# A change to a kernel

A Trainium2 kernel in Tile. Each change is traced through the code before it is run; then its result is given, and at the end why.

## The inputs

The reference program's inputs, by name, type and shape:

~~~text
x: float32 [16, 128, 256]
ctx_1024: float32 [16, 128, 128]
fside_BxSx2_0: float32 [16, 128, 2]
mask_BxS2_bf1: bool [16, 128]
L0_xattn_Wq: float32 [256, 256]
L0_xattn_Wkv: float32 [128, 512]
L0_xattn_Wout: float32 [256, 256]
L0_xattn_bout: float32 [256]
L0_ffn_Wq: float32 [256, 512]
L0_ffn_keys: float32 [4, 128, 2, 64]
L0_ffn_e_down: float32 [2048, 256]
L0_ffn_e_up: float32 [2048, 256]
L1_xattn_Wq: float32 [256, 2048]
L1_xattn_Wk: float32 [128, 1024]
L1_xattn_Wv: float32 [128, 1024]
L1_xattn_Wo: float32 [2048, 256]
L1_ffn_Wr: float32 [256, 7]
L1_ffn_br: float32 [7]
L1_ffn_gate_bias: float32 [7]
L1_ffn_Wup: float32 [7, 256, 256]
L1_ffn_bup: float32 [7, 256]
L1_ffn_Wgate: float32 [7, 256, 256]
L1_ffn_bgate: float32 [7, 256]
L1_ffn_Wdown: float32 [7, 256, 256]
L1_ffn_bdown: float32 [7, 256]
L1_ffn_Wsu: float32 [256, 256]
L1_ffn_bsu: float32 [256]
L1_ffn_Wsg: float32 [256, 256]
L1_ffn_bsg: float32 [256]
L1_ffn_Wsd: float32 [256, 256]
L1_ffn_bsd: float32 [256]
L2_xattn_Wq: float32 [256, 256]
L2_xattn_bq: float32 [256]
L2_xattn_Wk: float32 [128, 256]
L2_xattn_bk: float32 [256]
L2_xattn_Wv: float32 [128, 256]
L2_xattn_bv: float32 [256]
L2_xattn_Wkv_dca: float32 [128, 512]
L2_xattn_bkv_dca: float32 [512]
L2_xattn_qn_w: float32 [16]
L2_xattn_qn_b: float32 [16]
L2_xattn_kn_w: float32 [16]
L2_xattn_kn_b: float32 [16]
L2_xattn_kn_dca_w: float32 [16]
L2_xattn_kn_dca_b: float32 [16]
L2_xattn_Wo: float32 [256, 256]
L2_xattn_bo: float32 [256]
L2_ffn_w1: float32 [682, 256]
L2_ffn_w3: float32 [682, 256]
L2_ffn_w2: float32 [256, 682]
L3_xattn_Wq: float32 [256, 2048]
L3_xattn_Wk: float32 [128, 2048]
L3_xattn_Wv: float32 [128, 2048]
L3_xattn_Wo: float32 [2048, 256]
L3_xattn_gq: float32 [128]
L3_xattn_gk: float32 [128]
L3_ffn_gate_w: float32 [1024, 256]
L3_ffn_up_w: float32 [1024, 256]
L3_ffn_down_w: float32 [256, 1024]
~~~

## The kernel

This version passes the check below. Parts that the changes do not touch are left out, as marked.

~~~python
from contextlib import ExitStack
import concourse.bass as bass
import concourse.tile as tile
from concourse import mybir
from concourse._compat import with_exitstack
from concourse.masks import make_identity
F32 = mybir.dt.float32
U32 = mybir.dt.uint32
U8 = mybir.dt.uint8
AF = mybir.ActivationFunctionType
ALU = mybir.AluOpType
AX = mybir.AxisListType
PSUM = bass.MemoryType.PSUM
P = 128
D = 256
B = 16
# ... lines 17 to 21 left out
ROWS = {}
# ... lines 23 to 30 left out
NALL = ROWS["bkv_main"][0]
def bc(ap, axis, n):
    u = ap.unsqueeze(axis)
    shape = list(u.shape)
    shape[axis] = n
    return u.to_broadcast(shape)
class Net:
    def __init__(self, ctx, tc, a, out, nb):
        self.ctx, self.tc, self.nc, self.a, self.out, self.nb = ctx, tc, tc.nc, a, out, nb
        self.turn = 0
    def evac(self, out, in_, eng=None):
        if eng is None:
            eng = "v" if self.turn % 2 else "s"
            self.turn += 1
        if eng == "v":
            self.nc.vector.tensor_copy(out, in_)
        else:
            self.nc.scalar.copy(out, in_)
    def setup(self):
        nc, tc, ctx, a = self.nc, self.tc, self.ctx, self.a
        self.cpool = cp = ctx.enter_context(tc.tile_pool(name="const", bufs=1))
        self.wpool = ctx.enter_context(tc.tile_pool(name="weights", bufs=1))
        self.x = [cp.tile([P, D], F32, tag=f"x{b}", name=f"x{b}") for b in range(self.nb)]
        nc.sync.dma_start(out=self.x[0], in_=a["x"][0])
        self.rows = cp.tile([P, NALL], F32, tag="rows", name="rows")
        nc.scalar.dma_start(out=self.rows, in_=a["rows"][0:NALL].partition_broadcast(P))
        for b in range(1, self.nb):
# ... lines 58 to 65 stand in the diff
        self.mask16 = self.consts[:, 4:8]
        self.iota8 = self.consts[:, 8:16]
        self.ident = cp.tile([P, P], F32, tag="ident", name="ident")
        make_identity(nc, self.ident)
        self.eps5 = cp.tile([P, 1], F32, tag="eps5", name="eps5")
        nc.gpsimd.memset(self.eps5, 1e-5)
        self.mhalf = cp.tile([P, 1], F32, tag="mhalf", name="mhalf")
        nc.gpsimd.memset(self.mhalf, -0.5)
        self.eps6 = cp.tile([P, 1], F32, tag="eps6", name="eps6")
        nc.gpsimd.memset(self.eps6, 1e-6)
        self.ones = cp.tile([P, P], F32, tag="ones", name="ones")
        nc.gpsimd.memset(self.ones, 1.0)
    def row(self, name):
        at, w = ROWS[name]
        return self.rows[:, at : at + w]
    def load(self, pool, name, tag):
        src = self.a[name]
        n = src.shape[1]
        t = pool.tile([P, n], F32, tag=tag, name=f"w_{name}")
        step = 2048
        for i, at in enumerate(range(0, n, step)):
            end = min(n, at + step)
            self.nc.sync.dma_start(out=t[:, at:end], in_=src[:, at:end])
        return t
    def rsqrt_pool(self, out, var, n):
        self.nc.gpsimd.tensor_tensor(out, var, self.eps5.to_broadcast([P, n]), ALU.add)
        self.nc.gpsimd.tensor_tensor(out, out, self.mhalf.to_broadcast([P, n]), ALU.pow)
    def ln(self, pool, bs, tag="xn", rsqrt=None):
# ... lines 94 to 97 left out
        for i, b in enumerate(bs):
            nc.vector.bn_stats(out=st[:, i, :], in_=self.x[b])
            nc.vector.bn_aggr(out=mv[:, i, :], in_=st[:, i, :])
        rs = pool.tile([P, n], F32, tag="ln_rs", name=f"rs{bs[0]}")
        if rsqrt:
            rsqrt(rs, mv[:, :, 1], n)
        else:
            sd = pool.tile([P, n], F32, tag="ln_sd", name=f"sd{bs[0]}")
            nc.scalar.activation(sd, mv[:, :, 1], AF.Sqrt, bias=self.eps5)
            nc.vector.reciprocal(rs, sd)
        xn = pool.tile([P, n, D], F32, tag=tag, name=f"xn{bs[0]}")
        for i, b in enumerate(bs):
            nc.vector.tensor_scalar(
                xn[:, i, :], self.x[b], mv[:, i, 0:1], rs[:, i : i + 1], ALU.subtract, ALU.mult
            )
        return xn
    def lnT(self, pool, psum, bs, ptag="tr", rsqrt=None):
        nc = self.nc
        xn = self.ln(pool, bs, rsqrt=rsqrt)
        n = len(bs)
        xT = pool.tile([P, 2, n * P], F32, tag="xnT", name=f"xnT{bs[0]}")
        for c in range(2):
            ps = psum.tile([P, 512], F32, tag=ptag, name=f"pxT{bs[0]}_{c}")
            for i in range(n):
                nc.tensor.transpose(
                    ps[:, i * P : (i + 1) * P], xn[:, i, c * P : (c + 1) * P], self.ident
                )
            self.evac(xT[:, c, :], ps[:, : n * P])
        return xn, xT
    def groups(self, n):
        return [list(range(at, min(at + n, self.nb))) for at in range(0, self.nb, n)]
    def transposes(self, psum, src, n, name, tag="tr"):
        ps = psum.tile([P, n, P], F32, tag=tag, name=name)
        for i in range(n):
            self.nc.tensor.transpose(ps[:, i, :], src(i), self.ident)
        return ps
    def rope_tables(self):
        nc = self.nc
        n = B * 4
        with self.tc.tile_pool(name="rope", bufs=1) as pool:
            self.cosT = self.cpool.tile([P, B, 4, 2], F32, tag="cosT", name="cosT")
            self.sinT = self.cpool.tile([P, B, 4, 2], F32, tag="sinT", name="sinT")
            pos = pool.tile([P, B, 2], F32, tag="pos", name="pos")
            nc.sync.dma_start(out=pos, in_=self.a["pos"])
            ang = pool.tile([P, B, 2, 2], F32, tag="ang", name="ang")
# ... lines 143 to 145 left out
            for shift, is_cos in ((TWO_PI / 4, True), (0.0, False)):
# ... lines 147 to 149 left out
                nc.vector.tensor_scalar(k, t, 1.0 / TWO_PI, MAGIC, ALU.mult, ALU.add)
                nc.vector.tensor_scalar(k, k, MAGIC, None, ALU.subtract)
                nc.vector.scalar_tensor_tensor(t, k, -TWO_PI_HI, t, ALU.mult, ALU.add)
                nc.vector.scalar_tensor_tensor(t, k, -TWO_PI_LO, t, ALU.mult, ALU.add)
# ... lines 154 to 156 left out
                s3 = s.rearrange("p (b q) -> p b q", b=B)
# ... lines 158 to 163 left out
    def l0_attn(self, w):
        nc, tc = self.nc, self.tc
        Wq = [w[:, s * 512 : (s + 1) * 512].rearrange("p (k n) -> p k n", k=2) for s in range(2)]
        Wk = [w[:, 1024 + s * D : 1024 + (s + 1) * D] for s in range(2)]
        Wv = w[:, 1536:1792]
        Wo = w[:, 1792:2304].rearrange("p (c n) -> p c n", c=2)
        with ExitStack() as es:
            op = es.enter_context(tc.tile_pool(name="l0o", bufs=1))
            xp = es.enter_context(tc.tile_pool(name="l0x", bufs=2))
            sp = es.enter_context(tc.tile_pool(name="l0s", bufs=2))
            ep = es.enter_context(tc.tile_pool(name="l0e", bufs=3))
            mm = es.enter_context(tc.tile_pool(name="l0mm", bufs=2, space=PSUM))
            sc = es.enter_context(tc.tile_pool(name="l0sc", bufs=1, space=PSUM))
            od = es.enter_context(tc.tile_pool(name="l0od", bufs=2, space=PSUM))
# ... lines 178 to 180 left out
            self.ones_of = c0[:, 6:262].rearrange("p (g r) -> p g r", g=8)
            self.spread = c0[:, 262:518].rearrange("p (c n) -> p c n", c=2)
            self.less = op.tile([P, 2, P], F32, tag="less", name="less")
            nc.gpsimd.tensor_tensor(self.less, bc(c0[:, 0:2], 2, P), bc(self.ones, 1, 2), ALU.mult)
# ... lines 185 to 187 left out
            groups = self.groups(4)
            parts = {}
            def rotate(gi, xT):
                qT, kT = self.l0_rotate(xp, sp, mm, groups[gi], xT, Wq, Wk)
                for i, b in enumerate(groups[gi]):
                    tok = slice(i * P, (i + 1) * P)
# ... lines 194 to 199 left out
            for b in range(self.nb):
                nxt = None
                if b + 1 < self.nb:
                    if b % 4 == 1 and b // 4 + 1 < len(groups):
                        ahead = self.lnT(xp, mm, groups[b // 4 + 1], ptag="mm")[1]
# ... lines 205 to 217 left out
    def l0_rotate(self, xp, sp, mm, bs, xT, Wq, Wk):
# ... lines 219 to 223 left out
            ps = mm.tile([P, 512], F32, tag="mm", name=f"pt{g}_{k}")
# ... lines 225 to 231 left out
        cT = self.ctxT[:, g : g + len(bs), :].rearrange("p b t -> p (b t)")
        qT = xp.tile([P, 2, n], F32, tag="qT", name=f"qT{g}")
        kT = xp.tile([P, 2, n], F32, tag="kT", name=f"kT{g}")
        for c in range(2):
            cols = slice(c * P, (c + 1) * P)
# ... lines 237 to 239 left out
                    ps = mm.tile([P, 512], F32, tag="mm", name=f"p{name}{g}_{c}_{s}")
# ... lines 241 to 250 left out
    def l0_blocks(self, sp, b, qT, kT):
# ... lines 252 to 258 left out
        now["mx"] = sp.tile([P, 32], F32, tag="mx", name=f"mx{b}")
        return now
    def l0_maxima(self, sp, sc, b, c, now):
        nc = self.nc
        S = sc.tile([P, 4, 4, P], F32, tag="s", name=f"S{b}_{c}")
        for j in range(4):
            rows = slice(32 * j, 32 * j + 32)
            nc.tensor.matmul(S[:, j], now["qT"][rows, c, :], now["kbd"][rows, c], start=True, stop=True)
        mx = now["mx"].rearrange("p (g i) -> p g i", i=4)
# ... lines 268 to 274 left out
        nc.gpsimd.tensor_copy(wide, bc(now["mx"], 1, 4))
        ps = mm.tile([P, P], F32, tag="mm", name=f"pmx{b}")
# ... lines 277 to 280 left out
    def l0_values(self, mm, b, now, vpad, Wv):
        nc = self.nc
        pv = mm.tile([P, 8, 4, 8], F32, tag="mm", name=f"pv{b}")
# ... lines 284 to 287 left out
    def l0_terms(self, ep, sc, b, c, now):
# ... lines 289 to 291 left out
        for j in range(4):
            rows = slice(32 * j, 32 * j + 32)
# ... lines 294 to 296 left out
        for j in range(4):
            rows = slice(32 * j, 32 * j + 32)
            nc.tensor.matmul(flat(T[:, j]), self.less[rows, c, :], flat(now["mxbd"][rows]), start=False, stop=True)
        E = ep.tile([P, 4, 4, P], F32, tag="E", name=f"E{b}_{c}")
# ... lines 301 to 303 left out
    def l0_heads(self, od, b, c, now, vpad):
# ... lines 305 to 307 left out
        o, E = now["o"], now["E"]
# ... lines 309 to 321 left out
    def l0_out(self, sp, mm, b, now, Wo):
        nc = self.nc
        o = now["o"]
        rs = sp.tile([P, P], F32, tag="rs", name=f"rs{b}")
        nc.vector.reciprocal(rs, o[:, 2, :])
        pr = mm.tile([P, 2, P], F32, tag="mm", name=f"pr{b}")
# ... lines 328 to 331 left out
        oT = sp.tile([P, 2, P], F32, tag="oT", name=f"oT{b}")
        nc.vector.tensor_tensor(oT, o[:, 0:2, :], rw, ALU.mult)
        nc.gpsimd.tensor_tensor(self.x[b], self.x[b], self.row("bout0"), ALU.add)
        py = mm.tile([P, D], F32, tag="mm", name=f"py{b}")
# ... lines 336 to 338 left out
    def project(self, sp, tr, mm, b, o, Wo, bias):
        nc = self.nc
        pT = self.transposes(tr, lambda i: o[:, i * P : (i + 1) * P], 2, f"poT{b}")
        oT = sp.tile([P, 2, P], F32, tag="oT", name=f"oT{b}")
        nc.scalar.copy(oT, pT)
        nc.gpsimd.tensor_tensor(self.x[b], self.x[b], self.row(bias), ALU.add)
        py = mm.tile([P, D], F32, tag="mm", name=f"py{b}")
        for c in range(2):
            nc.tensor.matmul(py, oT[:, c, :], Wo[:, c, :], start=c == 0, stop=c == 1)
        nc.vector.tensor_tensor(self.x[b], py, self.x[b], ALU.add)
    def l0_ffn(self, w):
        nc, tc = self.nc, self.tc
        Wq = w[:, 0:1024].rearrange("p (c n) -> p c n", c=2)
        kb = w[:, 1024:2048].rearrange("p (h k) -> p h k", h=4)
        down = w[:, 2048:6144].rearrange("p (c e) -> p c e", c=2)
        up = w[:, 6144:10240].rearrange("p (a n) -> p a n", a=16)
        with ExitStack() as es:
            xp = es.enter_context(tc.tile_pool(name="f0x", bufs=2))
            sp = es.enter_context(tc.tile_pool(name="f0s", bufs=2))
            gp = es.enter_context(tc.tile_pool(name="f0g", bufs=8))
            hp = es.enter_context(tc.tile_pool(name="f0h", bufs=8))
            mm = es.enter_context(tc.tile_pool(name="f0mm", bufs=4, space=PSUM))
            rp = es.enter_context(tc.tile_pool(name="f0rp", bufs=3, space=PSUM))
            yp = es.enter_context(tc.tile_pool(name="f0yp", bufs=1, space=PSUM))
# ... lines 363 to 371 left out
                ps = mm.tile([P, 4, P], F32, tag="mm", name=f"fq{b}")
# ... lines 373 to 377 left out
                qT = sp.tile([P, 4, P], F32, tag="qT", name=f"fqT{b}")
# ... lines 379 to 382 left out
                ps = mm.tile([P, 4, P], F32, tag="mm", name=f"fh{b}_{q}")
# ... lines 384 to 407 left out
                        py = yp.tile([P, D], F32, tag="py", name=f"fy{b}")
# ... lines 409 to 414 left out
        for hp in range(2):
            ps = mm.tile([P, 512], F32, tag="mm", name=f"fs{b}_{hp}")
# ... lines 417 to 480 left out
        Wq = w[:, 0:4096].rearrange("p (c n) -> p c n", c=2)
        Wk = w[:, 4096:5120]
        Wv = w[:, 5120:6144]
        Wo = w[:, 6144:10240].rearrange("p (h n) -> p h n", h=16)
        scale = 1.0 / 128.0**0.5
# ... lines 486 to 507 left out
                kT = xp.tile([P, 8, n], F32, tag="kT", name=f"kT{bs[0]}")
                for h in range(8):
                    ps = mm.tile([P, 512], F32, tag="mm", name=f"pk{bs[0]}_{h}")
                    nc.tensor.matmul(ps[:, :n], Wk[:, h * P : (h + 1) * P], cT, start=True, stop=True)
                    self.evac(kT[:, h, :], ps[:, :n])
                qT = xp.tile([P, 16, n], F32, tag="qT", name=f"qT{bs[0]}", bufs=1)
                for h in range(16):
                    ps = mm.tile([P, 512], F32, tag="mm", name=f"pq{bs[0]}_{h}")
# ... lines 516 to 524 left out
                        ps = mm.tile([P, 512], F32, tag="mm", name=f"pv{b}_{s}")
# ... lines 526 to 529 left out
                    py = pop.tile([P, D], F32, tag="py", name=f"py{b}")
                    for grp in range(4):
                        S = mm.tile([P, 4, P], F32, tag="mm", name=f"S{b}_{grp}")
# ... lines 533 to 535 left out
                        E = sp.tile([P, 4, P], F32, tag="E", name=f"E{b}_{grp}")
                        nc.vector.tensor_tensor(E, S, bc(mb[:, b, :], 1, 4), ALU.add)
                        mx = sp.tile([P, 4], F32, tag="mx", name=f"mx{b}_{grp}")
                        nc.vector.tensor_reduce(mx, E, AX.X, ALU.max)
                        nc.vector.tensor_scalar(mx, mx, -BIG / 10, -scale, ALU.max, ALU.mult)
                        rs = sp.tile([P, 4], F32, tag="rs", name=f"rs{b}_{grp}")
# ... lines 542 to 551 left out
    def attend(self, sp, tr, pvp, py, b, grp, E, v, share, Wo):
        nc = self.nc
        pT = self.transposes(tr, lambda i: E[:, i, :], 4, f"pT{b}_{grp}")
        eT = sp.tile([P, 4, P], F32, tag="eT", name=f"eT{b}_{grp}")
        nc.vector.tensor_copy(eT, pT)
        po = pvp.tile([P, 4, P], F32, tag="po", name=f"po{b}_{grp}")
        for j in range(0, 4, share):
            nc.tensor.matmul(
                po[:, j : j + share, :].rearrange("p h q -> p (h q)"),
                v(4 * grp + j),
                eT[:, j : j + share, :].rearrange("p h q -> p (h q)"),
                start=True,
                stop=True,
            )
        oT = sp.tile([P, 4, P], F32, tag="oT", name=f"oT{b}_{grp}")
        self.evac(oT, po)
        for j in range(4):
            h = 4 * grp + j
            nc.tensor.matmul(py, oT[:, j, :], Wo[:, h, :], start=h == 0, stop=h == 15)
    def l1_ffn(self, w):
        nc, tc = self.nc, self.tc
        W = w[:, 0:12288].rearrange("p (e m c n) -> p e m c n", e=8, m=3, c=2)
# ... lines 574 to 576 left out
        with ExitStack() as es:
            op = es.enter_context(tc.tile_pool(name="f1o", bufs=1))
            xp = es.enter_context(tc.tile_pool(name="f1x", bufs=2))
            sp = es.enter_context(tc.tile_pool(name="f1s", bufs=2))
            tr = es.enter_context(tc.tile_pool(name="f1tr", bufs=2, space=PSUM))
# ... lines 582 to 584 left out
            groups = self.groups(4)
            ahead = self.lnT(xp, tr, groups[0])
            for gi, bs in enumerate(groups):
                _, xT = ahead
                if gi + 1 < len(groups):
                    ahead = self.lnT(xp, tr, groups[gi + 1])
                nb, n = len(bs), len(bs) * P
                probs = self.route(sp, mm, bs, xT, Wr)
                pT = tr.tile([8, 4, P], F32, tag="tr", name=f"prT{bs[0]}")
# ... lines 594 to 598 left out
                    ps = mm.tile([P, 512], F32, tag="mm", name=f"pbd{b}")
# ... lines 600 to 604 left out
                        ps = mm.tile([P, 512], F32, tag="mm", name=f"pu{bs[0]}_{e}_{m}")
# ... lines 606 to 612 left out
                        ps = mm.tile([P, 512], F32, tag="mm", name=f"pg{bs[0]}_{e}_{m}")
# ... lines 614 to 621 left out
                            ps = mm.tile([P, 2, D], F32, tag="mm", name=f"pd{b}_{e}")
# ... lines 623 to 630 left out
    def route(self, sp, mm, bs, xT, Wr):
        nc = self.nc
        g0, nb = bs[0], len(bs)
        small = lambda tag, dt=F32: sp.tile([P, nb, 8], dt, tag=tag, name=f"{tag}{g0}")
        ps = mm.tile([P, 4, 8], F32, tag="mm", name=f"pr{g0}")
# ... lines 636 to 669 left out
    def l2_attn(self, w):
        nc, tc = self.nc, self.tc
        Wq = w[:, 0:512].rearrange("p (c n) -> p c n", c=2)
        Wm = w[:, 512:1024]
        Wd = w[:, 1024:1536]
        Wo = w[:, 1536:2048].rearrange("p (c n) -> p c n", c=2)
        with ExitStack() as es:
            op = es.enter_context(tc.tile_pool(name="l2o", bufs=1))
            xp = es.enter_context(tc.tile_pool(name="l2x", bufs=2))
            sp = es.enter_context(tc.tile_pool(name="l2s", bufs=3))
            mm = es.enter_context(tc.tile_pool(name="l2mm", bufs=3, space=PSUM))
            tr = es.enter_context(tc.tile_pool(name="l2tr", bufs=3, space=PSUM))
            pvp = es.enter_context(tc.tile_pool(name="l2pv", bufs=2, space=PSUM))
# ... lines 683 to 690 left out
            ):
                for name, part in ((main, slice(0, 112)), (dca, slice(112, P))):
                    at, width = ROWS[name]
# ... lines 694 to 698 left out
            groups = self.groups(2)
            ahead = self.lnT(xp, tr, groups[0])
            for gi, bs in enumerate(groups):
                _, xT = ahead
                if gi + 1 < len(groups):
                    ahead = self.lnT(xp, tr, groups[gi + 1])
                nb = len(bs)
                qk = xp.tile([P, nb, 2, 16, 16], F32, tag="qk", name=f"qk{bs[0]}")
                v = xp.tile([P, nb, D], F32, tag="v", name=f"v{bs[0]}")
                for i, b in enumerate(bs):
                    pq = mm.tile([P, 512], F32, tag="mm", name=f"pq{b}")
# ... lines 710 to 716 left out
                    pk = mm.tile([P, 512], F32, tag="mm", name=f"pk{b}")
# ... lines 718 to 726 left out
    def norm_heads(self, sp, bs, qk, nw, nbi):
        nc = self.nc
        nb = len(bs)
# ... lines 730 to 735 left out
        sq = sp.tile([P, n, 16], F32, tag="nsq", name=f"nsq{bs[0]}", bufs=1)
# ... lines 737 to 739 left out
        nc.scalar.activation(r, r, AF.Sqrt, bias=self.eps6, scale=1.0 / 16)
# ... lines 741 to 745 left out
    def l2_batch(self, sp, mm, tr, pvp, b, qk, v, Wo):
        nc = self.nc
        qkf = qk.rearrange("p t h d -> p (t h d)")
        ps = self.transposes(tr, lambda i: qkf[:, i * P : (i + 1) * P], 4, f"pqkT{b}")
        qT = sp.tile([P, 2, P], F32, tag="qT", name=f"qT{b}", bufs=2)
        nc.scalar.copy(qT, ps[:, 0:2, :])
        kbd = sp.tile([P, 2, 4, P], F32, tag="kbd", name=f"kbd{b}", bufs=2)
        for c in range(2):
            nc.vector.tensor_tensor(kbd[:, c], bc(ps[:, 2 + c, :], 1, 4), bc(self.mask16, 2, P), ALU.mult)
        po = pvp.tile([P, 16, 16], F32, tag="po", name=f"po{b}")
        sets = (slice(0, 112), slice(112, P))
        for grp in range(4):
            c, j = grp // 2, grp % 2
            rows = slice(64 * j, 64 * j + 64)
            S = mm.tile([P, 4, P], F32, tag="mm", name=f"S{b}_{grp}")
            nc.tensor.matmul(
                S.rearrange("p h k -> p (h k)"),
                qT[rows, c, :],
                kbd[rows, c].rearrange("p h k -> p (h k)"),
# ... lines 765 to 767 left out
            mx = sp.tile([P, 2, 4], F32, tag="mx", name=f"mx{b}_{grp}")
            E = sp.tile([P, 4, P], F32, tag="E", name=f"E{b}_{grp}")
            for s, keys in enumerate(sets):
                nc.vector.tensor_reduce(mx[:, s, :], S[:, :, keys], AX.X, ALU.max)
            for s, keys in enumerate(sets):
                nc.vector.tensor_tensor(
                    E[:, :, keys], S[:, :, keys], bc(mx[:, s, :], 2, keys.stop - keys.start), ALU.subtract
                )
            nc.scalar.activation(E, E, AF.Exp, scale=0.25)
            rs = sp.tile([P, 2, 4], F32, tag="rs", name=f"rs{b}_{grp}")
            for s, keys in enumerate(sets):
                nc.vector.tensor_reduce(rs[:, s, :], E[:, :, keys], AX.X, ALU.add)
            nc.vector.reciprocal(rs, rs)
            for s, keys in enumerate(sets):
                nc.gpsimd.tensor_tensor(
                    E[:, :, keys], E[:, :, keys], bc(rs[:, s, :], 2, keys.stop - keys.start), ALU.mult
                )
            pT = self.transposes(tr, lambda i: E[:, i, :], 4, f"pT{b}_{grp}")
            eT = sp.tile([P, 4, P], F32, tag="eT", name=f"eT{b}_{grp}")
            nc.scalar.copy(eT, pT)
            for i in range(4):
                h = 4 * grp + i
                nc.tensor.matmul(po[:, h, :], eT[:, i, :], v[:, h * 16 : (h + 1) * 16], start=True, stop=True)
        o = sp.tile([P, D], F32, tag="o", name=f"o{b}")
        nc.scalar.copy(o, po.rearrange("p h d -> p (h d)"))
        self.project(sp, tr, mm, b, o, Wo, "bo2")
    def ternary(self, pool, psum, w, cols, parts, count):
        nc = self.nc
        n = len(cols)
        ab = pool.tile([P, n], F32, tag="ab", name=f"ab{cols[0][0]}")
        nc.gpsimd.memset(ab, 0.0)
        for i, ((at, end), p) in enumerate(zip(cols, parts)):
            nc.vector.tensor_reduce(ab[:p, i : i + 1], w[:p, at:end], AX.X, ALU.add, apply_absolute_value=True)
        tot = pool.tile([P, 1], F32, tag="tot", name=f"tot{cols[0][0]}")
        nc.vector.tensor_reduce(tot, ab, AX.X, ALU.add)
        ps = psum.tile([P, 512], F32, tag="mm", name=f"ptot{cols[0][0]}")
        nc.tensor.matmul(ps[:, 0:1], self.ones, tot, start=True, stop=True)
        s = pool.tile([P, 3], F32, tag="s", name=f"s{cols[0][0]}")
# ... lines 806 to 808 left out
        for i, ((at, end), p) in enumerate(zip(cols, parts)):
            W = w[:p, at:end]
            hi = pool.tile([P, end - at], F32, tag="hi", name=f"hi{at}")[:p]
            lo = pool.tile([P, end - at], F32, tag="lo", name=f"lo{at}")[:p]
            nc.vector.tensor_scalar(hi, W, s[:p, 1:2], s[:p, 0:1], ALU.is_gt, ALU.mult)
            nc.vector.tensor_scalar(lo, W, s[:p, 2:3], s[:p, 0:1], ALU.is_lt, ALU.mult)
            nc.vector.tensor_tensor(hi, hi, lo, ALU.subtract)
            nc.vector.tensor_tensor(hi, hi, W, ALU.subtract)
            nc.vector.tensor_tensor(W, W, hi, ALU.add)
    def l2_ffn(self, w):
# ... lines 819 to 821 left out
        chunks = [(at, min(P, H - at)) for at in range(0, H, P)]
        NC = len(chunks)
        with ExitStack() as es:
            xp = es.enter_context(tc.tile_pool(name="f2x", bufs=2))
            sp = es.enter_context(tc.tile_pool(name="f2s", bufs=2))
            tr = es.enter_context(tc.tile_pool(name="f2tr", bufs=2, space=PSUM))
            mm = es.enter_context(tc.tile_pool(name="f2mm", bufs=6, space=PSUM))
            groups = self.groups(4)
            ahead = self.lnT(xp, tr, groups[0])
            self.ternary(sp, mm, w, [(0, 2 * H)], [P], H * D)
            self.ternary(sp, mm, w, [(2 * H, 4 * H)], [P], H * D)
            o2 = 4 * H
            self.ternary(
                sp, mm, w, [(o2, o2 + 5 * D), (o2 + 5 * D, o2 + 6 * D)], [P, chunks[-1][1]], H * D
# ... lines 836 to 838 left out
            W2 = w[:, o2 : o2 + 6 * D].rearrange("p (k n) -> p k n", k=6)
            for gi, bs in enumerate(groups):
                _, xT = ahead
                if gi + 1 < len(groups):
                    ahead = self.lnT(xp, tr, groups[gi + 1])
                n = len(bs) * P
                gT = xp.tile([P, NC, n], F32, tag="gT", name=f"gT{bs[0]}")
                for k, (at, m) in enumerate(chunks):
                    p1 = mm.tile([P, 512], F32, tag="mm", name=f"p1_{bs[0]}_{k}")
                    p3 = mm.tile([P, 512], F32, tag="mm", name=f"p3_{bs[0]}_{k}")
                    for ps, Wx in ((p1, W1), (p3, W3)):
                        for c in range(2):
                            nc.tensor.matmul(
                                ps[:m, :n], Wx[:, c, at : at + m], xT[:, c, :], start=c == 0, stop=c == 1
                            )
                    nc.scalar.activation(gT[:m, k, :], p1[:m, :n], AF.Silu)
                    nc.vector.tensor_tensor(gT[:m, k, :], p3[:m, :n], gT[:m, k, :], ALU.mult)
                for i, b in enumerate(bs):
                    py = mm.tile([P, 512], F32, tag="mm", name=f"py{b}")
                    for k, (at, m) in enumerate(chunks):
                        nc.tensor.matmul(
                            py[:, :D], gT[:m, k, i * P : (i + 1) * P], W2[:m, k, :], start=k == 0, stop=k == NC - 1
                        )
                    nc.vector.tensor_tensor(self.x[b], py[:, :D], self.x[b], ALU.add)
    def l3_attn(self, w):
# ... lines 864 to 961 stand in the diff
        t3 = t.rearrange("p (k j) -> p k j", j=32)
        sc = pool.tile([P, nblk], F32, tag=f"{tag}sc", name=f"{tag}sc")
        nc.vector.tensor_reduce(sc, t3, AX.X, ALU.max, apply_absolute_value=True)
        nc.vector.tensor_scalar(sc, sc, 1.0 / 448.0, 1e-30, ALU.mult, ALU.max)
        rc = pool.tile([P, nblk], F32, tag=f"{tag}rc", name=f"{tag}rc")
        nc.vector.reciprocal(rc, sc)
        nc.vector.tensor_tensor(t3, t3, bc(rc, 2, 32), ALU.mult)
        m = pool.tile([P, n], F32, tag=f"{tag}m", name=f"{tag}m")
        nc.vector.tensor_scalar(m.bitcast(U32), t.bitcast(U32), 0x7F800000, None, ALU.bitwise_and)
        nc.vector.tensor_scalar(m, m, 2.0**-6, 1.5 * 2.0**20, ALU.max, ALU.mult)
        nc.vector.tensor_tensor(t, t, m, ALU.add)
        nc.vector.tensor_tensor(t, t, m, ALU.subtract)
        nc.gpsimd.tensor_tensor(t3, t3, bc(sc, 2, 32), ALU.mult)
    def l3_ffn(self, w):
        nc, tc = self.nc, self.tc
        with ExitStack() as es:
            op = es.enter_context(tc.tile_pool(name="f3o", bufs=1))
            xp = es.enter_context(tc.tile_pool(name="f3x", bufs=2))
            sp = es.enter_context(tc.tile_pool(name="f3s", bufs=2))
            tr = es.enter_context(tc.tile_pool(name="f3tr", bufs=3, space=PSUM))
            mm = es.enter_context(tc.tile_pool(name="f3mm", bufs=4, space=PSUM))
            W = [op.tile([P, 2, 1024], F32, tag=f"W{m}", name=f"W{m}") for m in range(2)]
            W.append(op.tile([P, 8, D], F32, tag="W2", name="W2"))
            for m in range(3):
                for q in range(2):
                    cols = w[:, m * 2048 + q * 1024 : m * 2048 + (q + 1) * 1024]
                    self.quantize(sp, cols, 32, "h")
                for r in range(0, 16, 4):
                    ps = self.transposes(
                        tr, lambda j: w[:, m * 2048 + (r + j) * P : m * 2048 + (r + j + 1) * P], 4, f"pW{m}_{r}"
                    )
                    if m < 2:
                        out = W[m][:, :, (r // 2) * P : (r // 2 + 2) * P].rearrange("p c (o k) -> p o c k", o=2)
                        self.evac(out, ps.rearrange("p (o c) k -> p o c k", o=2))
                    else:
                        o, k = r // 8, r % 8
                        self.evac(W[2][:, k : k + 4, o * P : (o + 1) * P], ps)
            for bs in self.groups(4):
                xn = self.ln(xp, bs)
                for i, b in enumerate(bs):
                    xq = xn[:, i, :]
                    self.quantize(sp, xq, 8, "x")
                    ps = self.transposes(tr, lambda j: xq[:, j * P : (j + 1) * P], 2, f"pxq{b}")
                    xT = sp.tile([P, 2, P], F32, tag="xT", name=f"xqT{b}")
                    nc.scalar.copy(xT, ps)
                    h = sp.tile([P, 1024], F32, tag="h", name=f"h{b}")
                    for s in range(2):
                        cols = slice(s * 512, (s + 1) * 512)
                        pg = mm.tile([P, 512], F32, tag="mm", name=f"pg{b}_{s}")
                        pu = mm.tile([P, 512], F32, tag="mm", name=f"pu{b}_{s}")
                        for ps, m in ((pg, 0), (pu, 1)):
                            for c in range(2):
                                nc.tensor.matmul(ps, xT[:, c, :], W[m][:, c, cols], start=c == 0, stop=c == 1)
                        nc.scalar.activation(h[:, cols], pg, AF.Silu)
                        nc.vector.tensor_tensor(h[:, cols], pu, h[:, cols], ALU.mult)
                    self.quantize(sp, h, 32, "h")
                    hT = sp.tile([P, 8, P], F32, tag="hT", name=f"hT{b}")
                    for s in range(2):
                        ps = self.transposes(tr, lambda j: h[:, (4 * s + j) * P : (4 * s + j + 1) * P], 4, f"phT{b}_{s}")
                        nc.scalar.copy(hT[:, 4 * s : 4 * s + 4, :], ps)
                    py = mm.tile([P, 512], F32, tag="mm", name=f"py{b}")
                    for k in range(8):
                        nc.tensor.matmul(py[:, :D], hT[:, k, :], W[2][:, k, :], start=k == 0, stop=k == 7)
                    nc.vector.tensor_tensor(self.x[b], py[:, :D], self.x[b], ALU.add)
                    nc.sync.dma_start(out=self.out[b], in_=self.x[b])
    def run(self):
        tc = self.tc
        self.setup()
        plan = [
            ("w_l0", "even", [self.l0_attn]), ("w_f0", "odd", [self.l0_ffn]),
            ("w_l1", "even", [self.l1_attn]), ("w_f1", "odd", [self.l1_ffn]),
            ("w_l2", "even", [self.l2_attn, self.l2_ffn]),
            ("w_l3", "odd", [self.l3_attn]), ("w_f3", "even", [self.l3_ffn]),
        ]
        loaded = []
        pools = [None, self.wpool]
        for i, (_, _, stages) in enumerate(plan):
            if i == 0:
                with tc.tile_pool(name="w0", bufs=1) as pool:
                    loaded = [self.load(pool, *plan[0][:2]), self.load(self.wpool, *plan[1][:2])]
                    self.rope_tables()
                    self.l0_attn(loaded[0])
                pools[0] = self.ctx.enter_context(tc.tile_pool(name="weights0", bufs=1))
            else:
                for stage in stages:
                    stage(loaded[i])
            if i + 2 < len(plan):
                loaded.append(self.load(pools[i % 2], *plan[i + 2][:2]))
@with_exitstack
def tile_net(ctx: ExitStack, tc: tile.TileContext, a, out, nb=B):
    Net(ctx, tc, a, out, nb).run()
def pack(np, i):
    def rows(w):
        k = w.shape[0] // P
        return w.reshape(k, P, w.shape[1]).transpose(1, 0, 2).reshape(P, -1)
    cat = lambda *x: np.ascontiguousarray(np.concatenate(x, axis=1))
    o = {}
    o["x"] = np.ascontiguousarray(i["x"])
    o["ctxT"] = np.ascontiguousarray(i["ctx_1024"].transpose(2, 0, 1).reshape(P, B * P))
    o["pos"] = np.ascontiguousarray(i["fside_BxSx2_0"].transpose(1, 0, 2))
    o["mask"] = np.ascontiguousarray(i["mask_BxS2_bf1"]).view(np.uint8).reshape(B * P)
    swap = np.arange(D) ^ 1
    wk0 = i["L0_xattn_Wkv"][:, :D]
    o["w_l0"] = cat(
        rows(i["L0_xattn_Wq"]), rows(i["L0_xattn_Wq"][:, swap]), wk0, wk0[:, swap],
        i["L0_xattn_Wkv"][:, D:], rows(i["L0_xattn_Wout"]),
    )
    r = np.arange(P) % 32
    j = np.arange(P) // 32
    c0 = np.zeros((P, 518), np.float32)
    for c in range(2):
# ... lines 1073 to 1075 left out
    for k in range(8):
        c, q = k // 4, k % 4
        c0[:, 6 + 32 * k + k : 6 + 32 * k + 32 : 8] = 1.0
        for g in range(4):
            at = 262 + c * P + 32 * g + 8 * q
            c0[32 * g + k, at : at + 8] = 1.0
    o["c0"] = c0
    kb = np.zeros((2, 64, 4, 2, P), np.float32)
    for s in range(2):
        kb[s, :, :, s, :] = i["L0_ffn_keys"][:, :, s, :].transpose(2, 0, 1)
    o["w_f0"] = cat(
        rows(i["L0_ffn_Wq"]), kb.reshape(P, 4 * 2 * P), rows(i["L0_ffn_e_down"].T), rows(i["L0_ffn_e_up"])
    )
    o["w_l1"] = cat(rows(i["L1_xattn_Wq"]), i["L1_xattn_Wk"], i["L1_xattn_Wv"], rows(i["L1_xattn_Wo"]))
    w1 = []
    for e in range(7):
        w1 += [rows(i["L1_ffn_Wup"][e]), rows(i["L1_ffn_Wgate"][e]), rows(i["L1_ffn_Wdown"][e])]
    w1 += [rows(i["L1_ffn_Wsu"]), rows(i["L1_ffn_Wsg"]), rows(i["L1_ffn_Wsd"]), rows(i["L1_ffn_Wr"])]
    for e, s in (("L1_ffn_bup", "L1_ffn_bsu"), ("L1_ffn_bgate", "L1_ffn_bsg")):
        both = np.concatenate([i[e], i[s][None]], axis=0)
        w1.append(both.reshape(8, 2, P).transpose(2, 0, 1).reshape(P, 16))
    o["w_f1"] = cat(*w1)
    o["bdown"] = np.ascontiguousarray(np.concatenate([i["L1_ffn_bdown"], i["L1_ffn_bsd"][None]], axis=0))
    def by_kind(kv):
        s = kv.shape[:-1]
        return kv.reshape(*s, 16, 2, 16).swapaxes(-3, -2).reshape(*s, 512)
    Wm = by_kind(np.concatenate([i["L2_xattn_Wk"], i["L2_xattn_Wv"]], axis=1))
    bm = by_kind(np.concatenate([i["L2_xattn_bk"], i["L2_xattn_bv"]]))
    w2t = np.zeros((6 * P, D), np.float32)
    w2t[:682] = i["L2_ffn_w2"].T
    o["w_l2"] = cat(
# ... lines 1107 to 1113 stand in the diff
        ("bout0", i["L0_xattn_bout"]), ("br", i["L1_ffn_br"]), ("gbias", i["L1_ffn_gate_bias"]),
        ("bq2", i["L2_xattn_bq"]), ("qn_w", i["L2_xattn_qn_w"]), ("kn_w", i["L2_xattn_kn_w"]),
        ("qn_b", i["L2_xattn_qn_b"]), ("kn_b", i["L2_xattn_kn_b"]), ("bo2", i["L2_xattn_bo"]),
        ("bkv_main", bm), ("bkv_dca", i["L2_xattn_bkv_dca"]),
        ("knd_w", i["L2_xattn_kn_dca_w"]), ("knd_b", i["L2_xattn_kn_dca_b"]),
# ... lines 1119 to 1125 stand in the diff
    c[ch, 4 + (ch % 64) // 16] = 1.0
    c[:, 8:16] = np.arange(8)
    o["consts"] = c
    return o
def kernel(**inputs):
    import numpy as np
    import concourse.bacc as bacc
    from concourse.bass_utils import run_bass_kernel_spmd as run
    arrays = pack(np, {k: np.asarray(v) for k, v in inputs.items()})
    nc = bacc.Bacc("TRN2", target_bir_lowering=False, num_devices=1)
    a = {
        k: nc.dram_tensor(f"in_{k}", v.shape, mybir.dt.from_np(v.dtype), kind="ExternalInput").ap()
        for k, v in arrays.items()
    }
    out = nc.dram_tensor("out", (B, P, D), F32, kind="ExternalOutput").ap()
    with tile.TileContext(nc) as tc:
        tile_net(tc, a, out)
    r = run(nc, [{f"in_{k}": v for k, v in arrays.items()}], core_ids=[0])
    return r.results[0]["out"]
~~~

## The check

Each version is built for the chip and then run in the instruction-level simulator with its race detector on. The run must end, and the outputs must be finite and agree with the reference within bounds. A version can fail by a data race, a semaphore race, a deadlock, NaN or inf, wrong values, a read of memory that it has not written, or a refusal by the build. The simulator fills memory that was never written with NaN and refuses most reads of bytes that still belong to an earlier tile. Tile gives a tile its slot at its first write; tiles of one tag take their slots in the order in which the code first writes them, while other ready work may be reordered; a deadlock over slots is found when the kernel is built.

## Change 1, to the kernel above

~~~diff
--- before.py
+++ after.py
@@ -58,8 +58,6 @@
             nc.sync.dma_start(out=self.x[b], in_=a["x"][b])
         self.ctxT = cp.tile([P, B, P], F32, tag="ctxT", name="ctxT")
         nc.scalar.dma_start(out=self.ctxT, in_=a["ctxT"].rearrange("p (b t) -> p b t", b=B))
-        self.colv = cp.tile([P, 2], F32, tag="colv", name="colv")
-        nc.scalar.dma_start(out=self.colv, in_=a["colv"])
         self.consts = cp.tile([P, 16], F32, tag="consts", name="consts")
         nc.scalar.dma_start(out=self.consts, in_=a["consts"])
         self.mask8 = self.consts[:, 0:4]
@@ -864,98 +862,154 @@
         nc, tc = self.nc, self.tc
         Wq = w[:, 0:4096].rearrange("p (c n) -> p c n", c=2)
         Wk = w[:, 4096:6144]
-        Wv = w[:, 6144:8192]
+        WvT = w[:, 6144:8192].rearrange("p (h c) -> p h c", h=16)
         Wo = w[:, 8192:12288].rearrange("p (h n) -> p h n", h=16)
         scale = 1.0 / 128.0**0.5
         with ExitStack() as es:
             op = es.enter_context(tc.tile_pool(name="l3o", bufs=1))
             xp = es.enter_context(tc.tile_pool(name="l3x", bufs=2))
-            sp = es.enter_context(tc.tile_pool(name="l3s", bufs=3))
-            mm = es.enter_context(tc.tile_pool(name="l3mm", bufs=2, space=PSUM))
-            tr = es.enter_context(tc.tile_pool(name="l3tr", bufs=2, space=PSUM))
-            pvp = es.enter_context(tc.tile_pool(name="l3pv", bufs=2, space=PSUM))
+            hp = es.enter_context(tc.tile_pool(name="l3h", bufs=6))
+            sp = es.enter_context(tc.tile_pool(name="l3s", bufs=2))
+            mm = es.enter_context(tc.tile_pool(name="l3mm", bufs=4, space=PSUM))
+            tr = es.enter_context(tc.tile_pool(name="l3tr", bufs=1, space=PSUM))
+            pvp = es.enter_context(tc.tile_pool(name="l3pv", bufs=1, space=PSUM))
             pop = es.enter_context(tc.tile_pool(name="l3po", bufs=1, space=PSUM))
-            gg = op.tile([P, 1], F32, tag="gg", name="gg")
-            nc.vector.tensor_tensor(gg, self.colv[:, 0:1], self.colv[:, 1:2], ALU.mult)
+            ssp = es.enter_context(tc.tile_pool(name="l3ss", bufs=1, space=PSUM))
+            ctx = op.tile([P, B, P], F32, tag="ctx", name="ctx")
+            nc.scalar.dma_start(out=ctx, in_=self.a["ctx"].rearrange("p (b c) -> p b c", b=B))
+            c3 = op.tile([P, 132], F32, tag="c3", name="c3")
+            nc.scalar.dma_start(out=c3, in_=self.a["c3"])
+            ones_of = c3[:, 0:128].rearrange("p (r n) -> p r n", r=4)
+            gains = op.tile([P, 2, P], F32, tag="gains", name="gains")
+            nc.scalar.dma_start(
+                out=gains.rearrange("p t d -> p (t d)"), in_=self.a["gains"].partition_broadcast(P)
+            )
+            nc.vector.tensor_tensor(gains[:, 0], gains[:, 0], gains[:, 1], ALU.mult)
+            spread = op.tile([P, 4, P], F32, tag="spread", name="spread")
+            nc.vector.tensor_tensor(spread, bc(gains[:, 0], 1, 4), bc(c3[:, 128:132], 2, P), ALU.mult)
+            for h in range(0, 16, 2):
+                ps = mm.tile([P, 2, D], F32, tag="mm", name=f"pw{h}")
+                for k in range(2):
+                    nc.tensor.matmul(ps[:, k], WvT[:, h + k], Wo[:, h + k], start=True, stop=True)
+                self.evac(Wo[:, h : h + 2], ps)
             groups = self.groups(2)
-            ahead = self.lnT(xp, tr, groups[0])
+            def project(gi):
+                bs = groups[gi]
+                g, nb, n = bs[0], len(bs), len(bs) * P
+                cT = self.ctxT[:, g : g + nb, :].rearrange("p b t -> p (b t)")
+                xT = self.lnT(xp, tr, bs, rsqrt=self.rsqrt_pool)[1]
+                yield
+                ps_ss = ssp.tile([P, n], F32, tag="ss", name=f"pssk{g}")
+                ks, qs = [], []
+                for r in range(4):
+                    k = hp.tile([P, 4, n], F32, tag="k", name=f"k{g}_{r}")
+                    sq = sp.tile([P, 4, n], F32, tag="sq", name=f"sqk{g}_{r}")
+                    for j in range(0, 4, 2):
+                        ps = mm.tile([P, 2, n], F32, tag="mm", name=f"pk{g}_{r}_{j}")
+                        for l in range(2):
+                            h = 4 * r + j + l
+                            nc.tensor.matmul(ps[:, l], Wk[:, h * P : (h + 1) * P], cT, start=True, stop=True)
+                        nc.scalar.copy(k[:, j : j + 2], ps)
+                        nc.gpsimd.tensor_tensor(sq[:, j : j + 2], k[:, j : j + 2], k[:, j : j + 2], ALU.mult)
+                    for j in range(4):
+                        nc.tensor.matmul(
+                            ps_ss[32 * j : 32 * j + 32, :], ones_of[:, r, :], sq[:, j], start=r == 0, stop=r == 3
+                        )
+                    ks.append(k)
+                    if r % 2:
+                        yield
+                rT = sp.tile([P, n], F32, tag="rT", name=f"rT{g}", bufs=1)
+                nc.vector.tensor_scalar(rT, ps_ss, 1.0 / P, 1e-5, ALU.mult, ALU.add)
+                nc.gpsimd.tensor_tensor(rT, rT, self.mhalf.to_broadcast([P, n]), ALU.pow)
+                ps_ss = ssp.tile([P, n], F32, tag="ss", name=f"pssq{g}")
+                for r in range(4):
+                    q = hp.tile([P, 4, n], F32, tag="q", name=f"q{g}_{r}")
+                    sq = sp.tile([P, 4, n], F32, tag="sq", name=f"sqq{g}_{r}")
+                    for j in range(0, 4, 2):
+                        ps = mm.tile([P, 2, n], F32, tag="mm", name=f"pq{g}_{r}_{j}")
+                        for l in range(2):
+                            h = 4 * r + j + l
+                            for c in range(2):
+                                nc.tensor.matmul(
+                                    ps[:, l], Wq[:, c, h * P : (h + 1) * P], xT[:, c, :], start=c == 0, stop=c == 1
+                                )
+                        nc.vector.tensor_copy(q[:, j : j + 2], ps)
+                        nc.scalar.activation(sq[:, j : j + 2], ps, AF.Square)
+                    for j in range(4):
+                        nc.tensor.matmul(
+                            ps_ss[32 * j : 32 * j + 32, :], ones_of[:, r, :], sq[:, j], start=r == 0, stop=r == 3
+                        )
+                    qs.append(q)
+                    if r % 2 == 0:
+                        pb = [mm.tile([P, 2, n], F32, tag="mm", name=f"pb{g}_{r}_{j}") for j in range(4)]
+                        for l in range(2):
+                            for j in range(4):
+                                rows = slice(32 * j, 32 * j + 32)
+                                nc.tensor.matmul(
+                                    pb[j][:, l], spread[rows, r + l, :], rT[rows, :], start=True, stop=True
+                                )
+                        for l in range(2):
+                            for j in range(4):
+                                kk = ks[r + l][:, j]
+                                nc.vector.tensor_tensor(kk, pb[j][:, l], kk, ALU.mult)
+                    yield
+                sT = sp.tile([P, n], F32, tag="sT", name=f"sT{g}", bufs=1)
+                nc.vector.tensor_scalar(sT, ps_ss, 1.0 / P, 1e-5, ALU.mult, ALU.add)
+                nc.gpsimd.tensor_tensor(sT, sT, self.mhalf.to_broadcast([P, n]), ALU.pow)
+                ps = tr.tile([P, nb, 4, 32], F32, tag="tr", name=f"psT{g}")
+                for i in range(nb):
+                    nc.tensor.transpose(
+                        ps[:, i].rearrange("p j r -> p (j r)"), sT[:, i * P : (i + 1) * P], self.ident
+                    )
+                sc = sp.tile([P, nb, 2, 4, 4], F32, tag="sc", name=f"sc{g}")
+                for s, f in enumerate((scale, -scale)):
+                    nc.vector.tensor_scalar_mul(
+                        sc[:, :, s], ps[:, :, :, 0:4].rearrange("p i j r -> p i r j"), f
+                    )
+                result[gi] = (ks, qs, sc)
+                yield
+            result = {}
+            for _ in project(0):
+                pass
             for gi, bs in enumerate(groups):
-                _, xT = ahead
-                if gi + 1 < len(groups):
-                    ahead = self.lnT(xp, tr, groups[gi + 1])
-                nb, n = len(bs), len(bs) * P
-                pss = pop.tile([P, nb, 16], F32, tag="pss", name=f"pss{bs[0]}")
-                qT = op.tile([P, 16, n], F32, tag="qT", name=f"qT{bs[0]}")
-                for h in range(16):
-                    ps = mm.tile([P, 512], F32, tag="mm", name=f"pq{bs[0]}_{h}")
-                    for c in range(2):
-                        nc.tensor.matmul(
-                            ps[:, :n], Wq[:, c, h * P : (h + 1) * P], xT[:, c, :], start=c == 0, stop=c == 1
-                        )
-                    nc.vector.tensor_copy(qT[:, h, :], ps[:, :n])
-                    sq = sp.tile([P, n], F32, tag="sq", name=f"sq{bs[0]}_{h}", bufs=2)
-                    nc.scalar.activation(sq, ps[:, :n], AF.Square)
-                    for i in range(nb):
-                        nc.tensor.matmul(
-                            pss[:, i, h : h + 1], sq[:, i * P : (i + 1) * P], self.ones[:, 0:1], start=True, stop=True
-                        )
-                ss = sp.tile([P, 2, nb, 16], F32, tag="ss", name=f"ss{bs[0]}", bufs=2)
-                nc.vector.tensor_copy(ss[:, 0], pss)
-                k = op.tile([P, nb, 16, P], F32, tag="k", name=f"k{bs[0]}")
-                for i, b in enumerate(bs):
-                    for s in range(4):
-                        cols = slice(s * 512, (s + 1) * 512)
-                        heads = slice(4 * s, 4 * s + 4)
-                        ps = mm.tile([P, 4, P], F32, tag="mm", name=f"pk{b}_{s}")
-                        nc.tensor.matmul(
-                            ps.rearrange("p h d -> p (h d)"), self.ctxT[:, b, :], Wk[:, cols], start=True, stop=True
-                        )
-                        nc.vector.tensor_copy(k[:, i, heads, :], ps)
-                        sq = sp.tile([P, 4, P], F32, tag="E", name=f"sqk{b}_{s}")
-                        nc.scalar.activation(sq, ps, AF.Square)
-                        nc.vector.tensor_reduce(ss[:, 1, i, heads], sq, AX.X, ALU.add)
-                nc.scalar.activation(ss, ss, AF.Sqrt, bias=self.eps5, scale=1.0 / P)
-                nc.vector.reciprocal(ss, ss)
-                qs = sp.tile([P, 2, nb, 16], F32, tag="qs", name=f"qs{bs[0]}", bufs=2)
-                nc.vector.tensor_scalar_mul(qs[:, 0], ss[:, 0], scale)
-                nc.vector.tensor_scalar_mul(qs[:, 1], ss[:, 0], -scale)
-                for i in range(nb):
-                    nc.gpsimd.tensor_tensor(k[:, i], k[:, i], bc(ss[:, 1, i, :], 2, P), ALU.mult)
+                ks, qs, sc = result.pop(gi)
+                more = project(gi + 1) if gi + 1 < len(groups) else iter(())
                 for i, b in enumerate(bs):
                     tok = slice(i * P, (i + 1) * P)
-                    kT = op.tile([P, 16, P], F32, tag="kT", name=f"kT{b}")
-                    v = op.tile([P, 16, P], F32, tag="v", name=f"v{b}")
-                    for s in range(4):
-                        heads = slice(4 * s, 4 * s + 4)
-                        ps = self.transposes(tr, lambda j: k[:, i, 4 * s + j, :], 4, f"pkT{b}_{s}")
-                        nc.vector.tensor_scalar_mul(kT[:, heads, :], ps, gg)
-                        ps = mm.tile([P, 4, P], F32, tag="mm", name=f"pv{b}_{s}")
-                        nc.tensor.matmul(
-                            ps.rearrange("p h d -> p (h d)"), self.ctxT[:, b, :], Wv[:, s * 512 : (s + 1) * 512],
-                            start=True, stop=True,
-                        )
-                        nc.scalar.copy(v[:, heads, :], ps)
                     py = pop.tile([P, D], F32, tag="py", name=f"py{b}")
-                    for grp in range(4):
-                        S = mm.tile([P, 4, P], F32, tag="mm", name=f"S{b}_{grp}")
+                    for r in range(4):
+                        S = mm.tile([P, 4, P], F32, tag="mm", name=f"S{b}_{r}")
                         for j in range(4):
-                            h = 4 * grp + j
-                            nc.tensor.matmul(S[:, j, :], qT[:, h, tok], kT[:, h, :], start=True, stop=True)
-                        mx = sp.tile([P, 4], F32, tag="mx", name=f"mx{b}_{grp}")
+                            nc.tensor.matmul(S[:, j, :], qs[r][:, j, tok], ks[r][:, j, tok], start=True, stop=True)
+                        mx = sp.tile([P, 4], F32, tag="mx", name=f"mx{b}_{r}", bufs=4)
                         nc.vector.tensor_reduce(mx, S, AX.X, ALU.max)
-                        nc.vector.tensor_tensor(mx, mx, qs[:, 1, i, 4 * grp : 4 * grp + 4], ALU.mult)
-                        rs = sp.tile([P, 4], F32, tag="rs", name=f"rs{b}_{grp}")
-                        E = sp.tile([P, 4, P], F32, tag="E", name=f"E{b}_{grp}")
+                        nc.vector.tensor_tensor(mx, mx, sc[:, i, 1, r], ALU.mult)
+                        rs = sp.tile([P, 4], F32, tag="rs", name=f"rs{b}_{r}", bufs=4)
+                        E = sp.tile([P, 4, P], F32, tag="E", name=f"E{b}_{r}", bufs=3)
                         for j in range(4):
-                            h = 4 * grp + j
                             nc.scalar.activation(
-                                E[:, j, :], S[:, j, :], AF.Exp, bias=mx[:, j : j + 1], scale=qs[:, 0, i, h : h + 1],
+                                E[:, j, :], S[:, j, :], AF.Exp, bias=mx[:, j : j + 1], scale=sc[:, i, 0, r, j : j + 1],
                                 accum_out=rs[:, j : j + 1],
                             )
                         nc.vector.reciprocal(rs, rs)
                         nc.gpsimd.tensor_tensor(E, E, bc(rs, 2, P), ALU.mult)
-                        self.attend(sp, tr, pvp, py, b, grp, E, lambda h: v[:, h, :], 1, Wo)
+                        next(more, None)
+                        pT = self.transposes(tr, lambda j: E[:, j, :], 4, f"pT{b}_{r}")
+                        eT = sp.tile([P, 4, P], F32, tag="eT", name=f"eT{b}_{r}")
+                        nc.vector.tensor_copy(eT, pT)
+                        po = pvp.tile([P, 4, P], F32, tag="po", name=f"po{b}_{r}")
+                        nc.tensor.matmul(
+                            po.rearrange("p h q -> p (h q)"), ctx[:, b, :], eT.rearrange("p h q -> p (h q)"),
+                            start=True, stop=True,
+                        )
+                        oT = sp.tile([P, 4, P], F32, tag="oT", name=f"oT{b}_{r}")
+                        self.evac(oT, po)
+                        for j in range(4):
+                            h = 4 * r + j
+                            nc.tensor.matmul(py, oT[:, j, :], Wo[:, h, :], start=h == 0, stop=h == 15)
                     nc.vector.tensor_tensor(self.x[b], py, self.x[b], ALU.add)
+                for _ in more:
+                    pass
     def quantize(self, pool, t, nblk, tag):
         nc = self.nc
         n = nblk * 32
@@ -1107,7 +1161,8 @@
         rows(i["L2_xattn_Wq"]), Wm, i["L2_xattn_Wkv_dca"], rows(i["L2_xattn_Wo"]),
         rows(i["L2_ffn_w1"].T), rows(i["L2_ffn_w3"].T), rows(w2t),
     )
-    o["w_l3"] = cat(rows(i["L3_xattn_Wq"]), i["L3_xattn_Wk"], i["L3_xattn_Wv"], rows(i["L3_xattn_Wo"]))
+    wvT = i["L3_xattn_Wv"].reshape(P, 16, P).transpose(2, 1, 0).reshape(P, 16 * P)
+    o["w_l3"] = cat(rows(i["L3_xattn_Wq"]), i["L3_xattn_Wk"], wvT, rows(i["L3_xattn_Wo"]))
     o["w_f3"] = cat(rows(i["L3_ffn_gate_w"]), rows(i["L3_ffn_up_w"]), rows(i["L3_ffn_down_w"]))
     row = np.zeros(NROW, np.float32)
     for name, v in (
@@ -1119,7 +1174,13 @@
     ):
         row[ROWS[name][0] : ROWS[name][0] + len(v)] = v
     o["rows"] = row
-    o["colv"] = np.ascontiguousarray(np.stack([i["L3_xattn_gq"], i["L3_xattn_gk"]], axis=1))
+    o["gains"] = np.concatenate([i["L3_xattn_gq"], i["L3_xattn_gk"]]).astype(np.float32)
+    o["ctx"] = np.ascontiguousarray(i["ctx_1024"].transpose(1, 0, 2).reshape(P, B * P))
+    c3 = np.zeros((P, 132), np.float32)
+    for r in range(4):
+        c3[:, 32 * r + r] = 1.0
+        c3[np.arange(P) % 32 == r, 128 + r] = 1.0
+    o["c3"] = c3
     c = np.zeros((P, 16), np.float32)
     ch = np.arange(P)
     c[ch, (ch % 32) // 8] = 1.0
~~~

### Trace

1. Hunks in diff order.
 - setup: `colv` and its DMA go away.
 - l3_attn, pools: `hp` (SBUF, bufs 6), `sp` bufs 3→2, and PSUM `mm` 4, `tr` 1, `pvp` 1, `pop` 1, `ssp` 1.
 - l3_attn, prologue: new tiles `ctx`, `c3`, `gains`, `spread`. `Wo` is overwritten by WvT·Wo products.
 - l3_attn, `project(gi)`: a generator with tags k, q, sq, rT, sT, sc, ss, mm, tr.
 - l3_attn, main loop: S, mx, rs, E, then `next(more, None)`, then pT, eT, po, oT, py.
 - pack: `wvT`, `gains`, `ctx`, `c3` replace the Wv layout and `colv`.

2. Removed names. `self.colv` was read only for `gg`, which is gone too. `kernel` builds a DRAM tensor for every key of `o`, so `a["ctx"]`, `a["c3"]` and `a["gains"]` exist. `self.mhalf` is set in setup.

3. PSUM total: mm `[P,2,256]` F32 = 2048 B × 4, and tr, po, py, ss one bank each. 4+1+1+1+1 = 8 banks, which fits.

4. Are the fused weights right? WvT[d, h, c] = Wv[c, h·128+d]. `matmul(ps[:, k], WvT[:, h+k], Wo[:, h+k])` gives sum over d of Wv[c,h,d]·Wo[d,n], shape [128 c, 256]. Later po = ctx[t,c]ᵀ·eT[t,q], indexed c by q, then contracted with Wo'[c,n]. The algebra holds. Wo is overwritten by `evac` after both products of the pair are read, and that order is tracked.

5. Do the norm sums share a bank badly? `ps_ss[32*j : 32*j+32, :]` with `ones_of[:, r, :]` (column r all ones) puts head 4r+j in row 32j+r and zeros in the quadrant's other rows. Each j owns one quadrant, and the Trainium skill's PSUM page clears the written bits per bank and quadrant, so start at r=0 for j=1 leaves quadrant 0 alone. Rows 4..31 hold 0, and (0+1e-5)^-0.5 is finite. These are column tiles with K=128, and that page allows different column tiles in one bank.

6. Row tiles of pb: lhsT `spread[rows, r+l, :]` and rhs `rT[rows, :]`, K=32. Row tile j writes only `pb[j]`, its own bank, so no two row tiles meet in a bank. The value is gq·gk[d]·rT[32j+r+l, t], correct for head 4(r+l)+j. With r=0 and r=2 and l=0,1, all of ks[0..3] is scaled once.

7. sc: sT is transposed to [q, 32j+r], the first 4 r taken and permuted to (r, j). `sc[:, i, 1, r]` is 4 heads in j order, matching S[:, j]. The maximum is taken before a positive scale, and negated by -scale: sound.

8. Slots of tag k. Each group makes four k tiles `[P,4,256]`, six slots. Group 0 holds k0_0..k0_3 in slots 0-3, and the readers run through `ks[r][:, j, tok]` for both batches, so k0_0 is last read by S1_0 (i=1, r=0). Calls to `next(more)` within batch 0:
 - r=0: lnT for group 1 (g=2).
 - r=1: k2_0, k2_1 in slots 4, 5.
 - r=2: k2_2, k2_3. k2_2 is the seventh tile and needs k0_0's release.
 - r=3: the q part begins.

9. Can S1_0 run ahead of k2_2? Both S and pk use tag mm, first written in code order. At call 3 the mm tiles are pk2_2_0, pk2_2_2, pk2_3_0, pk2_3_2. Their only reader is `nc.scalar.copy(k[:, j : j + 2], ps)`, which waits for k slots. These four hold all four mm slots. Next in mm order is S0_3, then more, then S1_0. S0_3 has no slot, S1_0 comes after it, and k0_0's release needs S1_0. That is a closed cycle, on every schedule. For q the matching tile q2_2 falls at batch 1, r=1, after S1_0, so q has no such cycle.

10. Does the build reach the scheduling of that cycle? SBUF bytes per partition during l3_attn, as growth is large (hp alone 48 KiB):
 - weights, tag odd: at least 12288·4 = 49152 (w_f1 is slightly wider, W alone being 12288 columns).
 - weights0, tag even: w_l1 = 10240·4 = 40960.
 - const: x 16384, ctxT 8192, ident 512, ones 512, cosT 512, sinT 512, consts 64, three one-column tiles at least 12: 26688, plus rows.
 - op: ctx 8192, c3 528, gains 1024, spread 2048 = 11792.
 - xp: (xn 2048 + xnT 2048)·2 = 8192, plus small statistics.
 - hp: 4096·6·2 = 49152.
 - sp: sq 8192, rT 1024, sT 1024, sc 512, mx and rs 128, E 6144, eT 4096, oT 4096 = 25216.
 Sum without rows: 49152+40960+26688+11792+8192+49152+25216 = 211152.

11. Rows: `self.row("bout0")` and `self.row("bo2")` are added to a 256-wide x, so each is 256 columns inside NALL; bq2, packed before `bkv_main`, is very likely a third. The ROWS lines are left out. Two rows give 2048 B, total 213200; three give 3072 B, total 214224, before statistics, padding and small rows. The SBUF page of the Trainium skill gives 224 − 16 = about 208 KiB, that is 212992 B. The lower bound is above it by 208 B and the likely sum by 1 to 2 KiB. For comparison, the old l3 pools had op 49152 + xp 8192 + sp about 21 KiB, roughly 15 KiB less, which fits.

12. Remaining places: POW on gpsimd has SBUF operands only. `sq` of k is computed by gpsimd from SBUF k, not PSUM. Square on scalar reads PSUM, legal. The po matmul moves 512 columns into one bank, legal. DMA shapes of ctx, c3 and gains match.

13. Weighing. Two build-time faults stand. The slot cycle of k2_2 against S1_0 through tag mm holds on every schedule. The space excess rests on a limit stated as approximate, yet the byte sum lies above it even at its lower bound. Pool space depends on tile shapes and bufs, and would be expected to be refused when the pools are laid out, ahead of the scheduling that finds the cycle; the printed text does not fix that order. The certain fault ranks above the one that depends on an approximate limit by a margin of only hundreds of bytes at the bound. The forecast is therefore a deadlock found at build, with a refusal for space as the close alternative.

Verdict before the run: it deadlocks (chance of passing: 3 in 100).

### Result

The version was refused by the build.

~~~text
ValueError: Not enough space for pool "l3s" with 24.75 kb per partition, max_allocated=0 in MemoryType.SB. There was 22.53125 kb per partition left
  Pool allocated at kernel.py:872
  line 1203, in kernel: tile_net(tc, a, out)
~~~

## Trying a fix

Steps 10 and 11 found it: `l3s` asks for 24.75 kb where 22.53125 kb is left, 2.21875 kb short. This repair is to free that, plus room for more `k` slots to end step 9's cycle, while keeping the interleaving of `project`.

~~~diff
--- before.py
+++ after.py
@@ -868,5 +868,5 @@
         with ExitStack() as es:
             op = es.enter_context(tc.tile_pool(name="l3o", bufs=1))
-            xp = es.enter_context(tc.tile_pool(name="l3x", bufs=2))
+            xp = es.enter_context(tc.tile_pool(name="l3x", bufs=1))
             hp = es.enter_context(tc.tile_pool(name="l3h", bufs=6))
             sp = es.enter_context(tc.tile_pool(name="l3s", bufs=2))
@@ -903,6 +903,6 @@
                 ks, qs = [], []
                 for r in range(4):
-                    k = hp.tile([P, 4, n], F32, tag="k", name=f"k{g}_{r}")
-                    sq = sp.tile([P, 4, n], F32, tag="sq", name=f"sqk{g}_{r}")
+                    k = hp.tile([P, 4, n], F32, tag="k", name=f"k{g}_{r}", bufs=8)
+                    sq = sp.tile([P, 4, n], F32, tag="sq", name=f"sqk{g}_{r}", bufs=1)
                     for j in range(0, 4, 2):
                         ps = mm.tile([P, 2, n], F32, tag="mm", name=f"pk{g}_{r}_{j}")
@@ -924,6 +924,6 @@
                 ps_ss = ssp.tile([P, n], F32, tag="ss", name=f"pssq{g}")
                 for r in range(4):
-                    q = hp.tile([P, 4, n], F32, tag="q", name=f"q{g}_{r}")
-                    sq = sp.tile([P, 4, n], F32, tag="sq", name=f"sqq{g}_{r}")
+                    q = hp.tile([P, 4, n], F32, tag="q", name=f"q{g}_{r}", bufs=5)
+                    sq = sp.tile([P, 4, n], F32, tag="sq", name=f"sqq{g}_{r}", bufs=1)
                     for j in range(0, 4, 2):
                         ps = mm.tile([P, 2, n], F32, tag="mm", name=f"pq{g}_{r}_{j}")
~~~

`l3x` gives back at least 4 KiB and `l3h` grows by 4 KiB, so about 22.53 kb stays for `l3s`, which now asks 20.75 kb. Eight `k` slots hold two groups, which ends step 9's cycle. With five, `q2_1` waits for `q0_0`, whose last reader S1_0 is written just before it. Single `sq` and `l3x` slots wait only for earlier instructions. What remains is a fault in values or races that the refusal hid. Chance of passing: 87 in 100.

The patched version passed the check.

The run confirms that the pools now fit and that no deadlock, race or wrong value remains in the simulator; the patched version was not run on a chip. The patch cures the space fault. It gives up the second `sq` slot, the second `l3x` slots and one `q` slot. `bufs=8` for `k` removes step 9's cycle by the code, though no run tested that hunk alone. Lowering `E` from `bufs=3` to 2 would free only 2 KiB, less than the 2.21875 kb that change 1 was short.

## Why change 1 failed

Every SBUF pool that is open at once must fit in the partition together; the message applies this rule, and the SBUF page's figure of about 208 KiB agrees with it. Before the change the large attention tiles `qT`, `k`, `kT` and `v` stood in a pool with `bufs=1`, so beside the resident weights each took one slot.

On a chip. The build refuses this version, so no program exists and nothing reaches a chip.

The trace in hindsight. Step 13 went wrong. Steps 10 and 11 had already put the sum above the limit even at its lower bound. Step 13 then set the slot cycle above this because the limit was "stated as approximate". It did so while expecting pool space to be refused before scheduling, though it held that the printed text does not fix that order. The message shows exactly that refusal.

Step 10 was also low by 128 B for `l3s`: it gave `mx` and `rs` 16 B a slot, and padding each to 32 B brings the pool to the size in the message. Its sum for the const pool leaves out the 12 B that it lists for the three one-column tiles: the items add up to 26700 B, not 26688 B. Counting `w_f1` beyond its 12288 columns, the statistics tiles and further `rows` entries, of which `bq2` is likely one, would only have widened the excess.

Steps 8 and 9 are consistent with the code, but no run reached that cycle. The patched version does not have it, because its eight `k` slots hold both groups' tiles.

To carry over. When a change adds or enlarges an SBUF pool, add up every open pool with small tiles padded. An excess found in that sum ranks ahead of a slot deadlock, since here the pool was refused before any deadlock was reported.
